# A change to a kernel

A Trainium2 kernel in raw Bass. Each change is traced through the code before it is run; then its result is given, and at the end why.

## The inputs

From the reference program:

~~~python
kernel_name = 'mk_hybrid_d1_jaxref_r4_53d7ef'
~~~

The reference program's inputs, by name, type and shape:

~~~text
L0_attn_a_X: float32 [2, 2048, 256]
L0_attn_a_ln1_w: float32 [2, 256]
L0_attn_a_ln1_b: float32 [2, 256]
L0_attn_a_ln2_w: float32 [2, 256]
L0_attn_a_ln2_b: float32 [2, 256]
L0_attn_a_WQ: float32 [2, 8, 256, 32]
L0_attn_a_WK: float32 [2, 8, 256, 32]
L0_attn_a_WV: float32 [2, 8, 256, 32]
L0_attn_a_gn_w: float32 [2, 256]
L0_attn_a_gn_b: float32 [2, 256]
L0_attn_a_WG: float32 [2, 256, 256]
L0_attn_a_WO: float32 [2, 256, 256]
L0_attn_a_ffn_w1: float32 [2, 256, 1024]
L0_attn_a_ffn_b1: float32 [2, 1024]
L0_attn_a_ffn_w2: float32 [2, 1024, 256]
L0_attn_a_ffn_b2: float32 [2, 256]
L0_attn_b_Wq: float32 [256, 256]
L0_attn_b_Wk: float32 [64, 256]
L0_attn_b_Wv: float32 [64, 256]
L0_attn_b_Wo: float32 [256, 256]
L0_attn_b_q_gain: float32 [16]
L0_attn_b_pair_mix: float32 [8, 2, 2]
L0_ffn_w_up: float32 [1024, 256]
L0_ffn_w_down: float32 [256, 1024]
~~~

## The kernel

This version passes the check below. Parts that the changes do not touch are left out, as marked.

~~~python
from contextlib import ExitStack
import numpy as np
import concourse.bass as bass
from concourse import mybir
F32 = mybir.dt.float32
F32R = mybir.dt.float32r
BF16 = mybir.dt.bfloat16
ALU = mybir.AluOpType
ACT = mybir.ActivationFunctionType
AX = mybir.AxisListType
P = 128
D = 256
KD = D // P
FF = 1024
MF = FF // P
B, S = 2, 2048
L = 2
T = B * S
NT = T // P
TB = 4
NB = NT // TB
BT = TB * P
EPS = 1e-5
# ... lines 24 to 29 left out
def skewed(eng, body, n, first=1, last=1):
# ... lines 31 to 41 left out
def high_half(nc, job):
    src, hi, _ = job
# ... lines 44 to 47 left out
def at_third(idx):
    return isinstance(idx, int) and idx == 3
def last_block(b):
    return isinstance(b, int) and b == NB
def final_block(b):
    return isinstance(b, int) and b == NB - 1
def after_last(b):
    return isinstance(b, int) and b > NB
def at_start(idx):
# ... lines 57 to 63 stand in the diff
        def sb(n, shape, dt=F32):
            return c.enter_context(nc.sbuf_tensor(f"{name}_{n}", shape, dt))
        own_sems = []
        def sem(n):
            own_sems.append(nc.alloc_semaphore(f"{name}_{n}"))
            return own_sems[-1]
        def bank(n):
            return c.enter_context(nc.psum_tensor(f"{name}_{n}", [P, BT], F32))
        stats = sb("stats", [P, TB, 6])
        work = sb("scale_work", [P, 3, TB])
        powers = sb("powers", [P, 3, TB])
        xn, xt, xt_hi, xt_lo, mv, scale = lane
        h = sb("h", [P, R, BT])
        h_hi = sb("h_hi", [P, R, BT], F32R)
        h_lo = sb("h_lo", [P, R, BT], F32R)
        if ternary:
            table_set = sb("table_set", [P, 1])
            h_sq = sb("h_sq", [P, MF + 2, BT])
            sq_sums = sb("sq_sums", [P, P])
            ones = sb("ones", [P, SEG])
            ms = sb("mean_square", [P, TB])
            rms = sb("rms", [P, 2, TB])
            inv_rms = sb("inv_rms", [P, 2, TB])
            sqp = bank("sqp")
            tp = [bank("tp0")] * KD
        else:
            tp = [bank(f"tp{k}") for k in range(KD)]
        if values is not None:
            v_sums = sb("v_weight_sums", [P, KD, H])
        if make_ternary:
            h_dump = sb("abs_weights", [P, 2 * BT])
            below = sb("below", [P, BT])
# ... lines 96 to 98 left out
            all_ones = sb("all_ones", [P, P])
        if window is not None:
            mixed = sb("mixed", [P, 2, 2, D])
        if first_input is not None:
            x_in = sb("x_in", [P, 2, TB, D])
        hp = [bank(f"hp{k}") for k in range(2)]
        yp = [[bank(f"yp{k}{s}") for s in range(2)] for k in range(2)]
        pool_waited, dve_waited = sem("pool_waited"), sem("dve_waited")
        prefetched = sem("prefetched")
        hi_done = sem("hi_done")
        v_cleared = sem("v_cleared")
        v_summed, v_centred = sem("v_summed"), sem("v_centred")
# ... lines 111 to 123 left out
        added = sem("added")
# ... lines 125 to 140 left out
        y_full = sem("y_full")
        y_done = sem("y_done")
        in_loaded = [sem(f"in_loaded{k}") for k in range(2)]
# ... lines 144 to 149 stand in the diff
        TOTAL = NB + (next_norm is not None)
        MEASURED = TOTAL + (next_norm == "ternary")
        KNOWN = 2 if ready else 0
        BEGUN = 2 if begun else 1
        at_first, at_second = (3, 5) if ternary else (1, 4)
# ... lines 155 to 184 left out
        def to_do(b):
            return live(b, NB) and not done(b)
# ... lines 187 to 189 left out
        def _(sp):
# ... lines 191 to 227 left out
            if loads:
                sp.wait_ge(prefetched, 16 * len(loads))
        @block.gpsimd
        def _(pool):
            if retired:
                nc.clear_and_free_semaphores(retired)
# ... lines 234 to 237 left out
            pool.wait_ge(powers_set, 4 if ternary else 3)
            if make_ternary:
                nc.gpsimd.memset(all_ones[:, :], 1.0).then_inc(ones_set, 1)
            if ready:
                pool.sem_inc(work_done, KNOWN * (5 if ternary else 1))
# ... lines 243 to 252 left out
            def window_gain():
                gain = window["gain"]
                pool.wait_ge(prefetched, 16 * len(loads))
                nc.gpsimd.memset(gain[:, WH:WH + WKV], 1.0)
                apart(pool, pool_waited)
                nc.gpsimd.tensor_scalar(gain[:, 0:WH], gain[:, 0:WH], WD ** -0.5, None, ALU.mult).then_inc(gain_set, 1)
            def first_head_scales():
# ... lines 260 to 265 left out
                nc.gpsimd.tensor_tensor(rms[:, 2, :], rms[:, 1, :], window["gain"][:, :], ALU.mult).then_inc(head_scaled, 1)
# ... lines 267 to 280 left out
            def scales(b, k):
# ... lines 282 to 288 left out
                nc.gpsimd.tensor_scalar(work[:, 0, :], mv[:, k, :, 1], EPS, None, ALU.add).then_inc(work_done, 1)
# ... lines 290 to 292 left out
            def squared_scales(b, k):
# ... lines 294 to 297 left out
                nc.gpsimd.tensor_scalar(work[:, 0, :], var, EPS, None, ALU.add).then_inc(work_done, 1)
# ... lines 299 to 311 left out
            def plain_scale(b, k):
# ... lines 313 to 315 left out
                nc.gpsimd.tensor_scalar(work[:, 0, :], mv[:, k, :, 1], EPS, None, ALU.add).then_inc(work_done, 1)
# ... lines 317 to 333 left out
            def add_squares(b, m, par):
# ... lines 335 to 338 left out
                nc.gpsimd.tensor_tensor(both, both, h_sq[:, m + 1, :], ALU.add).then_inc(sq_added, 1)
            def rows_rms(b):
# ... lines 341 to 345 left out
                nc.gpsimd.tensor_scalar(rms[:, 1, :], rms[:, 0, :], 1e-8, None, ALU.add).then_inc(rms_work, 1)
# ... lines 347 to 352 stand in the diff
                    for t in range(TB):
                        last = nc.gpsimd.tensor_tensor(blk[:, t, :], blk[:, t, :], x_in[:, k % 2, t, :], ALU.add)
# ... lines 355 to 357 left out
                for t in range(TB):
                    last = nc.gpsimd.tensor_tensor(blk[:, t, :], blk[:, t, :], out_bias[:, :], ALU.add)
                last.then_inc(added, 1)
# ... lines 361 to 399 left out
        def _(dve):
# ... lines 401 to 442 left out
            def residual(b, k):
# ... lines 444 to 446 left out
                dve.wait_ge(inv_done if ternary else added, b + 1)
                for s in range(2):
                    dve.wait_ge(y_full, 2 * b + s + 1)
                    if not ternary:
                        two = rows(b, 2 * s, 2)
                        nc.vector.tensor_tensor(two, yp[k][s][:, :].rearrange("p (t d) -> p t d", t=2), two, ALU.add
                                                ).then_inc(y_done, 1)
                        continue
                    for t in (2 * s, 2 * s + 1):
                        one = rows(b, t).rearrange("p o d -> p (o d)")
# ... lines 457 to 462 stand in the diff
                nc.vector.tensor_reduce(v_sums[:, :, :], vw, axis=AX.X, op=ALU.add).then_inc(v_summed, 1)
                dve.wait_ge(v_summed, 1)
                for j in range(KD):
                    last = nc.vector.scalar_tensor_tensor(
                        out=vw[:, j, :, :], in0=v_sums[:, j, :].unsqueeze(2).to_broadcast([P, H, HD]),
                        scalar=-1.0 / HD, in1=vw[:, j, :, :], op0=ALU.mult, op1=ALU.add)
# ... lines 469 to 487 left out
            def mix_weights(step):
                wo, mix, out_hi, out_lo = window["wo"], window["mix"], window["out_hi"], window["out_lo"]
                for a in range(2):
                    if step == 0:
                        if a == 0:
                            dve.wait_ge(prefetched, 16 * len(loads))
                        nc.vector.tensor_scalar(mixed[:, 0, a, :], wo[:, 0, :], mix[:, 0, a:a + 1], None, ALU.mult
                                                ).then_inc(mix_first, 1)
                    if step == 1:
                        dve.wait_ge(mix_first, a + 1)
                        nc.vector.scalar_tensor_tensor(out=mixed[:, 1, a, :], in0=wo[:, 1, :],
                                                       scalar=mix[:, 1, a:a + 1], in1=mixed[:, 0, a, :],
                                                       op0=ALU.mult, op1=ALU.add).then_inc(mix_whole, 1)
# ... lines 501 to 507 left out
            def first_square_sums():
                dve.wait_ge(v_cleared, 1)
                dve.wait_ge(sq_done, 1)
                nc.vector.tensor_reduce(window["sq_sum"][:, :], window["sq"][:, :, :],
                                        axis=AX.X, op=ALU.add).then_inc(sq_sum_done, 1)
# ... lines 513 to 528 left out
            def first_pad():
                heads, rot = WH + WKV, window["rot"]
                dve.wait_ge(rot_done, 1)
                nc.vector.tensor_tensor(rot[:, 0, :, :], rot[:, 0, :, :], rot[:, 1, :, :], ALU.add).then_inc(rot_sum_done, 1)
# ... lines 533 to 564 left out
                    nc.vector.tensor_copy(window["masks"][:, v_, :, cols].rearrange("p h (u m) -> p h u m", u=PAIRS),
                                          window["win_masks"][:, 2 if c_ else v_, :, :].unsqueeze(2).to_broadcast(
                                              [P, 2, PAIRS, P]))
                if g == 3 and window is not None and m == 5:
                    nc.vector.tensor_copy(window["ident_b"][:, :, :], window["win_masks"][:, 3, :, :])
                if g == 3 and window is not None and m == 6:
                    nc.vector.tensor_copy(window["ident_r"][:, :], ident[:, :])
            def body(i):
                for k in range(2):
                    g = 2 * i + k
                    b = g - 2
                    for m in range(MF):
# ... lines 577 to 590 left out
                        if 1 <= m < 3 and unmeasured(g):
                            statistics(g, 2 * m - 2)
# ... lines 593 to 599 stand in the diff
                        if isinstance(g, int):
                            for_next_stage(step_of(g), m)
            if ready:
                dve.sem_inc(xt_ready, KD * BEGUN)
                dve.sem_inc(stats_done, KNOWN * TB)
                dve.sem_inc(mv_done, KNOWN)
                dve.sem_inc(xn_done, BEGUN)
# ... lines 607 to 612 stand in the diff
            def hidden(b, m):
                act.wait_ge(h_full, MF * b + m + 1)
                at_least(act, h_ready, MF * b + m - R + 1)
                if m == R - 1:
                    at_least(act, y_full, 2 * b)
# ... lines 618 to 624 left out
                nc.scalar.activation(h_hi[:, m % R, :], hp[m % 2][:, :], fn, bias=bias).then_inc(h_read, 1)
# ... lines 626 to 632 left out
            def inputs(b, j, k):
                act.wait_ge(tp_full, KD * b + j + 1)
                at_least(act, h_full, MF * (b - 1))
                if ternary:
                    nc.scalar.activation(xt_hi[:, k, j, :], tp[j][:, :], ACT.Copy).then_inc(xt_read, 1)
# ... lines 638 to 647 left out
            def sums_out(b):
                act.wait_ge(sums_full, b + 1)
                at_least(act, ms_full, b)
                nc.scalar.activation(sq_sums[:, :], sqp[:, 0:P], ACT.Copy, scale=1.0 / FF).then_inc(sums_moved, 1)
            def first_raw(n):
# ... lines 653 to 657 left out
                nc.scalar.activation(window["raw"][:, n, :], tp[0][:, 0:(WH + 2 * WKV) * WD], ACT.Copy).then_inc(raw_done, 1)
            def for_next_stage(g, m):
# ... lines 660 to 664 left out
                if g == 3 and m == 0 and halves:
                    act.wait_ge(prefetched, 16 * len(loads))
# ... lines 667 to 670 left out
                if g == 2 and m >= 4 and make_ternary:
                    if m == 4:
                        act.wait_ge(prefetched, 16 * len(loads))
                    else:
                        act.wait_ge(w_summed, m - 4)
                    j, half = m // 2 - 2, m % 2
# ... lines 677 to 704 left out
        def _(pe):
            up_passes = [(xt_hi, w) for w in up] + [(xt_lo, up[0])]
            down_passes = [(h_hi, w) for w in down] + [(h_lo, down[0])]
            def up_product(b, m, k):
# ... lines 709 to 712 left out
                for n, (j, x, w) in enumerate(todo):
                    last = nc.tensor.matmul(hp[m % 2][:, :], w[:, j, m * P:(m + 1) * P], x[:, k, j, :],
                                            start=(n == 0), stop=(n == len(todo) - 1))
                last.then_inc(h_full, 1)
            def down_product(b, m, k, between=None):
# ... lines 718 to 723 stand in the diff
                    for n, (x, w) in enumerate(down_passes):
                        last_pass = n == len(down_passes) - 1
                        last = nc.tensor.matmul(yp[k][t // 2][:, (t % 2) * D:(t % 2 + 1) * D],
# ... lines 727 to 729 left out
                    if m == MF - 1 and t % 2 == 1:
                        last.then_inc(y_full, 1)
# ... lines 732 to 774 left out
            def transpose_sums(b):
                pe.wait_ge(sums_moved, b + 1)
                nc.tensor.transpose(sqp[:, 0:P], sq_sums[:, :], ident[:, :]).then_inc(ms_full, 1)
            def first_project(n):
# ... lines 779 to 781 left out
                qkv = window["qkv"]
# ... lines 783 to 793 left out
            def made_before():
                if ready:
                    pe.sem_inc(tp_full, KD * BEGUN)
                if begun:
                    pe.sem_inc(h_full, MF)
                    pe.sem_inc(h_used, MF - 1)
                    pe.sem_inc(y_full, 2)
# ... lines 801 to 832 left out
H, HD = 8, 32
HG = 4
NG = H // HG
CPB = S // BT
def retention_tables():
    half = HD // 2
# ... lines 839 to 842 left out
    up = vec[None, :] ** power
# ... lines 844 to 848 left out
    rotary = np.stack([cos, sin], 1).reshape(S // P, P, 2, 2, HD).transpose(1, 0, 2, 3, 4)
    gamma = 1.0 - np.exp(np.linspace(np.log(1.0 / 32), np.log(1.0 / 128), H))
    p = np.arange(P, dtype=np.float64)[:, None]
    decay = np.repeat(gamma, HD)[None, :] ** -p
    group_eps = EPS * gamma[None, :] ** (-2.0 * p)
    row = np.arange(P)
    carry = np.stack([dup(vec)[row % HD] * gamma[HG * j + row // HD] ** P for j in range(NG)], 1)
    own = row[:, None] // HD == row[None, :] // HD
    state = carry[:, :, None] * own[:, None, :]
    causal = (row[None, :] >= row[:, None]).astype(np.float64)
    return {k: np.ascontiguousarray(v, np.float32) for k, v in
            dict(rotary=rotary, decay=decay, group_eps=group_eps, carry=carry, state_decay=state,
                 causal=causal).items()}
def retention(nc, name, X, ident, lane, *, qkv, gate, out_w, norm, gn, rotary, decay, group_eps, carry, state_decay,
              causal, next_up, next_down, next_bias, scratch, loads=(), halves=(), next_norm=None, first=None, retired=()):
    with ExitStack() as c:
        def sb(n, shape, dt=F32):
            return c.enter_context(nc.sbuf_tensor(f"{name}_{n}", shape, dt))
        own_sems = []
        def sem(n):
            own_sems.append(nc.alloc_semaphore(f"{name}_{n}"))
            return own_sems[-1]
# ... lines 871 to 877 left out
        minus_half = sb("minus_half", [P, 2 * H])
# ... lines 879 to 887 left out
        gt = sb("gate", [P, 2, KD, BT])
# ... lines 889 to 892 left out
        rstd = sb("rstd", [P, 2 * H])
        yt = sb("yt", [P, KD, HT])
        gy_hi = sb("gy_hi", [P, KD, HT], F32R)
        gy_lo = sb("gy_lo", [P, KD, HT], F32R)
        tr = [c.enter_context(nc.psum_tensor(f"{name}_tr{k}", [P, BT], F32)) for k in range(2)]
        pj = [c.enter_context(nc.psum_tensor(f"{name}_pj{k}", [P, BT], F32)) for k in range(2)]
        sc = c.enter_context(nc.psum_tensor(f"{name}_sc", [P, HG, BT], F32))
        yp, kv, back, vp = (sc[:, h, HT:2 * HT] for h in range(HG))
        R = 4
        h, h_hi, h_lo = scratch
        hp = (pj[0], tr[0])
        next_y = (sc[:, 3, :], sc[:, 1, :])
        next_tp = (sc[:, 0, :], sc[:, 2, :])
        next_scaled, next_xn_done, next_tp_full = sem("next_scaled"), sem("next_xn_done"), sem("next_tp_full")
        next_xt_read, h_full, h_read = sem("next_xt_read"), sem("h_full"), sem("h_read")
        h_ready, h_used, next_y_full = sem("h_ready"), sem("h_used"), sem("next_y_full")
# ... lines 909 to 913 left out
        x_loaded = [sem(f"x_loaded{k}") for k in range(NB)] if first is not None else []
# ... lines 915 to 920 stand in the diff
        mv_done = sem("mv_done")
# ... lines 922 to 942 left out
        y_full = sem("y_full")
# ... lines 944 to 960 left out
        NH = NT // 2
        AHEAD = 2 * TB
        HALVES = {(1, 5): 0, (1, 6): 1, (1, 7): 2, (N, 1): 3, (N, 2): 4, (N, 3): 5, (N, 5): 6, (N, 6): 7}
        block = c.enter_context(nc.Block(no_gpsimd_drain=True))
# ... lines 965 to 967 left out
        def rows(i, at, t, n=1):
# ... lines 969 to 974 left out
        def _(sp):
            if first is not None:
                for t in range(TB):
                    sp.dma_start(X[:, t, :], first["x"][P * t:P * (t + 1), :]).then_inc(tile_loaded[t], 16)
# ... lines 979 to 991 left out
            sp.wait_ge(prefetched, 16 * len(loads))
        @block.gpsimd
        def _(pool):
            if retired:
                nc.clear_and_free_semaphores(retired)
            nc.gpsimd.memset(minus_half[:, :], -0.5).then_inc(consts_set, 1)
# ... lines 998 to 1005 left out
            def scales(b, at):
# ... lines 1007 to 1012 left out
                nc.gpsimd.tensor_scalar(work[:, 0, kinds - 1, :], var, EPS, None, ALU.add).then_inc(eps_added, 1)
# ... lines 1014 to 1029 left out
            def first_scale(b):
                pool.wait_ge(mv_done, b + 1)
                apart(pool, pool_waited)
                nc.gpsimd.tensor_scalar(work[:, 0, 0, :], mv[:, b, :, 1], 1.0 if first is None else 1.0 + EPS,
                                        EPS if first is None else EPS * EPS, ALU.mult, ALU.add).then_inc(eps_added, 1)
# ... lines 1035 to 1037 left out
            def scale_in_place(b):
                apart(pool, pool_waited)
                nc.gpsimd.tensor_scalar(work[:, 0, 1, :], mv[:, b, :, 1], EPS, None, ALU.add).then_inc(eps_added, 1)
# ... lines 1041 to 1050 left out
            def second_scale():
# ... lines 1052 to 1055 left out
                nc.gpsimd.tensor_scalar(work[:, 0, 0, :], mv[:, 1, :, 1], EPS, None, ALU.add).then_inc(eps_added, 1)
# ... lines 1057 to 1059 left out
            def rotary_sum(n, at):
                pool.wait_ge(qk_read, n + 1)
                r, whole_ = at % 2, qk[:, at % TB, :, :, :]
                nc.gpsimd.tensor_tensor(whole_, whole_, qk_sin[:, r, :, :, :], ALU.add).then_inc(qk_done, 1)
            def group_rstd(q, at):
                pool.wait_ge(var_done, q + 1)
                at_least(pool, yn_done, q)
                nc.gpsimd.tensor_tensor(rstd[:, :], sums[:, 1, :], minus_half[:, :], ALU.pow).then_inc(rstd_done, 1)
# ... lines 1068 to 1071 left out
            def gated(q, at):
                pool.wait_ge(yt_read, q + 1)
                half = at % 2
# ... lines 1075 to 1101 left out
        def _(dve):
            def centre_values():
                vw = first["values"].rearrange("p k (h d) -> p k h d", h=H)
                dve.wait_ge(qkv_loaded, 16)
                nc.vector.tensor_reduce(v_sums[:, :, :], vw, axis=AX.X, op=ALU.add).then_inc(v_summed, 1)
# ... lines 1107 to 1157 left out
            def masked(n, at):
# ... lines 1159 to 1161 left out
                else:
                    dve.wait_ge(y_full, n)
# ... lines 1164 to 1168 left out
            def values(n, at):
                dve.wait_ge(v_full, n + 1)
                at_least(dve, y_full, n - 1)
                nc.vector.tensor_tensor(v[:, at % 2, :, :].rearrange("p h d -> p (h d)"), vp, decay[:, :], ALU.mult
                                        ).then_inc(v_done, 1)
            def next_state(n, at):
# ... lines 1175 to 1177 left out
                nc.vector.tensor_tensor(state_in[:, :, :], kv[:, 0:NG * HD].rearrange("p (j e) -> p j e", j=NG),
                                        own_state[:, par, :, :], ALU.add).then_inc(in_done, 1)
# ... lines 1180 to 1186 left out
            def square_sums(q):
                dve.wait_ge(sq_done, q + 1)
                at_least(dve, rstd_done, q)
                nc.vector.tensor_reduce(sums[:, 0, :], y_sq[:, :, :].rearrange("p t (h d) -> p (t h) d", h=H),
                                        axis=AX.X, op=ALU.add).then_inc(sq_sum_done, 1)
# ... lines 1192 to 1226 left out
            def hidden_low(m):
                dve.wait_ge(h_read, m + 1)
# ... lines 1229 to 1239 stand in the diff
                square_sums(NH - 2)
                gated_low(NH - 3)
# ... lines 1242 to 1253 left out
                residual(NH - 1, i, NH - 1 - 4 * i)
                next_input_low(0)
# ... lines 1256 to 1262 stand in the diff
                    return
                if fresh(b) or (after_last(b) and i == N):
# ... lines 1265 to 1269 left out
            def body(i):
# ... lines 1271 to 1273 left out
                for k in range(U):
# ... lines 1275 to 1321 left out
                    if isinstance(i, int) and (i, k) in HALVES:
                        dve.wait_ge(hi_done, HALVES[i, k] + 1)
                        low_half(nc, halves[HALVES[i, k]])
            if first is None:
# ... lines 1326 to 1331 stand in the diff
            def normalise(b, i, at):
                act.wait_ge(scale_done, b + 1)
# ... lines 1334 to 1362 left out
            def gates(b, m, at):
                act.wait_ge(g_full, KD * b + m + 1)
                at_least(act, gy_done, 2 * (b - 1))
                nc.scalar.activation(gt[:, at % 2, m, :], pj[1][:, :], ACT.Silu).then_inc(g_done, 1)
            def columns_out(n, at):
                act.wait_ge(y_full, n + 1)
# ... lines 1369 to 1392 left out
            def hidden(m):
# ... lines 1394 to 1398 left out
                nc.scalar.activation(h_hi[:, m % R, :], hp[m % 2][:, :], ACT.Silu, bias=bias).then_inc(h_read, 1)
# ... lines 1400 to 1430 left out
            def next_high(i, k):
                if isinstance(i, int) and (i, k) in HALVES:
                    act.wait_ge(prefetched, 16 * len(loads))
                    high_half(nc, halves[HALVES[i, k]]).then_inc(hi_done, 1)
            def body(i):
# ... lines 1436 to 1438 left out
                for k in range(U):
# ... lines 1440 to 1446 left out
                    if t % 2 == 0:
                        half = (k - AHEAD - 4) // 2
# ... lines 1449 to 1455 left out
                        half = (k - AHEAD - 6) // 2
# ... lines 1457 to 1466 left out
                    else:
# ... lines 1468 to 1479 left out
                        half = (k - AHEAD - 5) // 2
# ... lines 1481 to 1504 left out
        def _(pe):
# ... lines 1506 to 1516 left out
            def project_heads(n, b, at):
# ... lines 1518 to 1523 left out
                three(pj[0][:, :], tokens(at), lambda a, j: qkv[a][:, j, 0:2 * D], KD if halved else None
                      ).then_inc(qk_full, 1)
# ... lines 1526 to 1531 stand in the diff
            def gate_product(b, m, g, at):
# ... lines 1533 to 1551 left out
            def transpose_heads(n, at):
                pe.wait_ge(qk_done, n + 1)
                at_least(pe, tq_done, n)
                for f in range(2):
                    for j in range(NG):
                        col = (f * NG + j) * P
                        last = nc.tensor.transpose(
                            tr[0][:, col:col + P],
# ... lines 1560 to 1565 stand in the diff
                at_least(pe, y_moved, n - 1)
                at_least(pe, in_done, n - 1)
                at_least(pe, y_done, n - 1)
                for j in range(NG):
                    for h in range(HG):
                        strip = slice(HD * h, HD * (h + 1))
                        last = nc.tensor.matmul(sc[:, h, j * P:(j + 1) * P], qkt[strip, at % 2, 1, j, :],
                                                qkt[strip, at % 2, 0, j, :], start=True, stop=True)
                last.then_inc(sc_full, 1)
            def chunk_out(n, at):
# ... lines 1576 to 1598 left out
                last.then_inc(y_full, 1)
# ... lines 1600 to 1644 left out
            def down_product(m):
                pe.wait_ge(h_ready, m + 1)
                passes = [(h_hi, next_down[0]), (h_hi, next_down[1]), (h_lo, next_down[0])]
                for t in range(TB):
# ... lines 1649 to 1653 left out
                    if m == MF - 1 and t % 2 == 1:
                        last.then_inc(next_y_full, 1)
# ... lines 1656 to 1693 left out
            def body(i):
# ... lines 1695 to 1697 left out
                for k in range(U):
# ... lines 1699 to 1717 left out
                    else:
                        half = (k - AHEAD - 7) // 2
                        if live(4 * i + half, NH):
                            out_product(4 * i + half)
                        half = (k - AHEAD - 5) // 2
# ... lines 1723 to 1732 left out
WH, WKV, WD = 16, 4, 16
# ... lines 1734 to 1738 left out
def window_tables():
    half = WD // 2
# ... lines 1741 to 1747 left out
    own, before = np.where(m <= n, 0.0, MASKED), np.where(m > n, 0.0, MASKED)
    none = np.full((P, WIN), MASKED)
    kinds = [np.concatenate(x, 1) for x in ((own, none), (own, before), (before, own))]
    kinds.append(np.tile(np.eye(WIN), (2, 2)))
    at = (np.arange(P) % SEG)[:, None] + SEG * np.arange(WIN // SEG)[None, :]
    mask = np.stack([kind[at] for kind in kinds], 1)
    return {"win_rotary": np.ascontiguousarray(tab, np.float32), "win_masks": mask.astype(np.float32)}
def window_attention(nc, name, X, ident, lane, *, qkv, out_w, gain, win_rotary, masks, ident_b, ident_r, minus_half,
                     padded, kt, v_odd, v_even, raw, sq, sq_sum, rms, rot, retired=()):
    R = 4
    with ExitStack() as c:
        def sb(n, shape, dt=F32):
            return c.enter_context(nc.sbuf_tensor(f"{name}_{n}", shape, dt))
        own_sems = []
        def sem(n):
            own_sems.append(nc.alloc_semaphore(f"{name}_{n}"))
            return own_sems[-1]
        NH = WH + WKV
# ... lines 1766 to 1771 left out
        next_xn, _, lane_hi, lane_lo, next_mv, next_scale = lane
# ... lines 1773 to 1780 left out
        y_cols = sb("y_cols", [P, NC * PAIRS, P])
        inv = sb("inv", [P, 2, NC * PAIRS * WKV])
        yn = sb("yn", [P, NC, PAIRS * WKV * WD])
        yt_hi = sb("yt_hi", [P, 2, NC, WIN], F32R)
        yt_lo = sb("yt_lo", [P, 2, NC, WIN], F32R)
        sc = c.enter_context(nc.psum_tensor(f"{name}_sc", [P, WKV, BT], F32))
        wide = c.enter_context(nc.psum_tensor(f"{name}_wide", [P, BT], F32))
        tp = c.enter_context(nc.psum_tensor(f"{name}_tp", [P, BT], F32))
        pj = c.enter_context(nc.psum_tensor(f"{name}_pj", [P, BT], F32))
        tr = c.enter_context(nc.psum_tensor(f"{name}_tr", [P, BT], F32))
        pool_waited, dve_waited = sem("pool_waited"), sem("dve_waited")
        powers_set = sem("powers_set")
        next_stats_done, next_mv_done, next_work_done, next_scale_done, next_xn_done, next_tp_full, next_hi_done = (
            sem(f"next_{n}") for n in ("stats_done", "mv_done", "work_done", "scale_done", "xn_done", "tp_full", "hi_done"))
        stats_done = sem("stats_done")
# ... lines 1796 to 1824 left out
        y_full = sem("y_full")
# ... lines 1826 to 1838 left out
        block = c.enter_context(nc.Block(no_gpsimd_drain=True))
# ... lines 1840 to 1863 left out
        def _(pool):
            if retired:
                nc.clear_and_free_semaphores(retired)
# ... lines 1867 to 1876 left out
            def next_scales():
# ... lines 1878 to 1880 left out
                nc.gpsimd.tensor_scalar(next_work[:, 0, :], var, EPS, None, ALU.add).then_inc(next_work_done, 1)
# ... lines 1882 to 1895 left out
            def norm_scale(n, k):
# ... lines 1897 to 1899 left out
                nc.gpsimd.tensor_scalar(work[:, :], mv[:, k % 2, 1:2], EPS, None, ALU.add).then_inc(eps_added, 1)
# ... lines 1901 to 1903 left out
            def values(n, k):
                r = k % R
                pool.wait_ge(raw_done, n + 1)
                at_least(pool, y_full, n - 1)
                v_cols = raw[:, k % 2, NH * WD:QKV].rearrange("p (g d) -> p g d", g=WKV)
                apart(pool, pool_waited)
                nc.gpsimd.tensor_copy(v_odd[:, r, :, 0:WD], v_cols).then_inc(v_work, 1)
                pool.wait_ge(v_work, 2 * n + 1)
                apart(pool, pool_waited)
                nc.gpsimd.tensor_copy(v_even[0:WIN, r, :, 0:WD], v_cols[0:WIN]).then_inc(v_work, 1)
                pool.wait_ge(v_work, 2 * n + 2)
                apart(pool, pool_waited)
                nc.gpsimd.tensor_copy(v_even[WIN:P, (r + 2) % R, :, 0:WD], v_cols[WIN:P]).then_inc(v_done, 1)
                pool.wait_ge(v_done, n + 1)
            def head_scales(n):
# ... lines 1919 to 1923 left out
                nc.gpsimd.tensor_tensor(rms[:, 2, :], rms[:, 1, :], gain[:, :], ALU.mult).then_inc(rms_done, 1)
# ... lines 1925 to 1950 left out
        def _(dve):
# ... lines 1952 to 1955 left out
            for ready in (rot_done, rot_sum_done):
                dve.sem_inc(ready, 1)
            for ready in (stats_done, mv_done, xn_done):
                dve.sem_inc(ready, TB)
# ... lines 1960 to 2126 left out
        def _(act):
# ... lines 2128 to 2225 left out
        def _(pe):
# ... lines 2227 to 2263 left out
            def transpose_keys(n, k):
# ... lines 2265 to 2267 left out
                nc.tensor.transpose(tr[:, D:D + P], padded[:, k % 2, 2 * PAIRS, :, :].rearrange("p g d -> p (g d)"),
                                    ident[:, :]).then_inc(tk_full, 1)
# ... lines 2270 to 2316 left out
            def weighted(n, k):
# ... lines 2318 to 2330 left out
                last.then_inc(y_full, 1)
# ... lines 2332 to 2345 left out
            def out_product(n):
# ... lines 2347 to 2352 left out
                three(pj[:, 0:D], lambda a, j: ys[a][:, j, :, :].rearrange("p c n -> p (c n)"),
                      lambda b, j: out_w[b][:, j, :]).then_inc(wo_full, 1)
# ... lines 2355 to 2413 left out
def hybrid_block(nc, d, out):
    x_blocks = d["x"].rearrange("(b q) d -> b q d", q=BT)
    out_blocks = out.rearrange("(b q) d -> b q d", q=BT)
    with nc.cleanup_on_exit(), ExitStack() as ctx:
        def sb(n, shape, dt=F32, at=ctx):
            return at.enter_context(nc.sbuf_tensor(n, shape, dt))
        def pair(n, shape, at):
            return [sb(f"{n}_{half}", shape, F32R, at) for half in ("hi", "lo")]
        def whole(t):
            return t[tuple(slice(None) for _ in t.shape)]
        X = sb("X", [P, NT, D])
        staging = sb("staging", [P, 2 * KD * FF])
        kept = {n: sb(f"c_{n}", list(d[n].shape)) for n in ("ident", "ln1", "ln2", "gn", "b1", "b2")}
        ident = kept["ident"]
        xn = sb("xn", [P, TB, D])
        xt = sb("xt", [P, KD, BT])
        xt_hi = sb("xt_hi", [P, 2, KD, BT], F32R)
        xt_lo = sb("xt_lo", [P, 2, KD, BT], F32R)
        lane = (xn, xt, xt_hi, xt_lo, sb("mean_var", [P, 2, TB, 2]), sb("scale", [P, 2, TB]))
        up_t = sb("up_ternary", [P, KD, FF], F32R)
        down_t = sb("down_ternary", [P, MF, D], F32R)
# ... lines 2435 to 2446 left out
        win_stage, at = {}, 0
# ... lines 2448 to 2457 left out
        with ExitStack() as c:
            tabs = {n: sb(n, list(d[n].shape), at=c)
                    for n in ("rotary", "decay", "group_eps", "carry", "state_decay", "causal")}
            qkv = pair("qkv", [P, KD, 3 * D], c)
            gate = pair("gate", [P, KD, D], c)
            out_w = pair("out_w", [P, KD, D], c)
            up = pair("up", [P, KD, FF], c)
            down = pair("down", [P, MF, D], c)
# ... lines 2466 to 2474 left out
            values = [st[0][0][:, :, 2 * D:3 * D] for st in ret_stages]
            early = [(whole(kept[n]), d[n]) for n in ("ident", "ln1")]
            tables = [(whole(t), d[n]) for n, t in (*tabs.items(), *kept.items()) if n not in ("ident", "ln1")]
            flat = "p k n -> p (k n)"
            make_ternary = [(st[0].rearrange(flat), whole(t).rearrange(flat))
                            for st, t in zip(ternary_stages, (up_t, down_t))]
            for_hidden = (staging[:, 0:4 * BT].rearrange("p (r n) -> p r n", n=BT),
                          up_t[:, :, :].rearrange("p k (r n) -> p (k r) n", n=BT),
                          down_t[:, :, :].rearrange("p (r m) n -> p r (m n)", r=4))
            used = ()
            for layer in range(L):
                last = layer == L - 1
                used = retention(nc, f"ret{layer}", X, ident, lane, qkv=qkv, gate=gate, out_w=out_w,
                          norm=kept["ln1"][:, layer], gn=kept["gn"][:, layer], loads=ffn_stages[layer],
                          halves=ffn_halves[layer], next_norm=kept["ln2"][:, layer],
                          next_up=up, next_down=down, next_bias=kept["b1"][:, layer], scratch=for_hidden,
                          retired=used, first=None if layer else dict(x=d["x"], early=early, weights=ret_stages[0], tables=tables,
                                                        halves=ret_halves[0], values=values[0]), **tabs)
                used = ffn(nc, f"ffn{layer}", X, ident, lane, retired=used, up=up, down=down, norm=kept["ln2"][:, layer],
                    hidden_bias=kept["b1"][:, layer], out_bias=kept["b2"][:, layer],
                    first_input=x_blocks if last else None,
# ... lines 2496 to 2502 stand in the diff
        gain = staging[:, gain_at:gain_at + WH + WKV]
        NH = WH + WKV
        for_window = dict(masks=sb("win_masks", [P, 2, 2, NC * PAIRS * P], BF16), ident_b=sb("win_ident_b", [P, 2, P], BF16),
                          ident_r=sb("win_ident_r", [P, P], F32R), minus_half=sb("win_minus_half", [P, NH]),
                          padded=sb("win_padded", [P, 2, NH // WKV, WKV, SEG]), kt=sb("win_kt", [P, 4, 4, WIN]),
# ... lines 2508 to 2514 stand in the diff
                        rotary=win_stage["win_rotary"][0], **for_window),
            next_norm="window")
        used = window_attention(nc, "wa", X, ident, lane, retired=used, qkv=win_qkv, out_w=win_out, gain=gain,
                         win_rotary=win_stage["win_rotary"][0], **for_window)
        ffn(nc, "ternary_ffn1", X, ident, lane, retired=used, up=(up_t,), down=(down_t,), out_dram=out_blocks)
def lay_out(i):
    def get(n):
        return np.asarray(i[n])
    def a(n):
# ... lines 2524 to 2532 left out
    return dict(
        x=a("X").reshape(T, D),
        ln1=on_partitions(a("ln1_w"), a("ln1_b")),
        ln2=on_partitions(a("ln2_w"), a("ln2_b")),
        gn=on_partitions(a("gn_w"), a("gn_b")),
# ... lines 2538 to 2546 left out
        ident=np.eye(P, dtype=np.float32),
# ... lines 2548 to 2560 left out
~~~

## The check

Each version is built for the chip and then run in the instruction-level simulator with its race detector on. The run must end, and the outputs must be finite and agree with the reference within bounds. A version can fail by a data race, a semaphore race, a deadlock, NaN or inf, wrong values, a read of memory that it has not written, or a refusal by the build. The simulator fills memory that was never written with NaN and refuses most reads of bytes that still belong to an earlier tile. The race detector takes semaphore waits and drains, with what follows from them, as order. Queue order serves between TensorE's matmuls and transposes, except in the row-tile case below; on another engine it does not order a compute instruction's write after an earlier compute instruction's read, whatever the distance. It also counts as data races, when nothing orders them, two engines on one PSUM bank and 32-partition quadrant, reads included; two matmuls from different row tiles of one tiling mode into one bank and quadrant; and two Pool instructions in which different Q7 cores both read or both write the same 16 partitions, the cores being counted from each operand's start partition. A wait on an engine's compute instruction covers its earlier compute instructions. Most reads of SBUF or PSUM bytes last written under another tensor's name are refused, padding included.

## Change 1, to the kernel above

~~~diff
--- before.py
+++ after.py
@@ -57,7 +57,7 @@
     return isinstance(idx, int) and idx == 0
 def ffn(nc, name, X, ident, lane, *, up, down, norm=None, hidden_bias=None, out_bias=None,
         first_input=None, out_dram=None, loads=(), halves=(), values=None, make_ternary=(), window=None,
-        next_norm=None, ready=True, begun=False, retired=()):
+        next_norm=None, ready=True, begun=False, retired=(), owed=None):
     ternary = norm is None
     R = 4
     with ExitStack() as c:
@@ -144,6 +144,8 @@
         stored = [sem(f"stored{k}") for k in range(2)]
         stored_last = [sem(f"stored_last{t}") for t in range(TB)]
         bias_in = sem("bias_in")
+        owed_done = sem("owed_done")
+        OWED = {"begun": ((yp[1][1], 0), (yp[0][1], 2)), "last": ((yp[1][0], NT - TB), (yp[1][1], NT - TB + 2))}
         N = NB // 2
         YD = TB if ternary else 2
         block = c.enter_context(nc.Block(no_gpsimd_drain=True))
@@ -347,6 +349,8 @@
             def add_constants(b, i, k):
                 pool.wait_ge(xn_done, b + 1)
                 blk = rows(b, 0, TB)
+                if owed is not None and at_start(b):
+                    pool.wait_ge(owed_done, 2)
                 if first_input is not None:
                     pool.wait_ge(in_loaded[k % 2], 16 * (i + k // 2 + 1))
                     apart(pool, pool_waited)
@@ -457,6 +461,14 @@
                         nc.vector.scalar_tensor_tensor(out=one, in0=yp[k][s][:, (t % 2) * D:(t % 2 + 1) * D],
                                                        scalar=inv_rms[:, k, t:t + 1], in1=one,
                                                        op0=ALU.mult, op1=ALU.add).then_inc(y_done, 1)
+            def owed_residual():
+                for out, t in OWED[owed]:
+                    two = X[:, t:t + 2, :]
+                    nc.vector.tensor_tensor(two, out[:, :].rearrange("p (t d) -> p t d", t=2), two, ALU.add
+                                            ).then_inc(owed_done, 1)
+            def last_sums_left():
+                dve.wait_ge(added, NB)
+                dve.wait_ge(y_full, 2 * NB)
             def centre_values():
                 vw = values.rearrange("p k (h d) -> p k h d", h=H)
                 dve.wait_ge(prefetched, 16 * len(loads))
@@ -593,7 +605,9 @@
                             statistics(g, 2 * m - 1)
                             if m == 2:
                                 aggregate(g, k)
-                        if m == 3 and not ternary and to_do(b - 1):
+                        if m == 3 and not ternary and final_block(b - 1):
+                            last_sums_left()
+                        elif m == 3 and not ternary and to_do(b - 1):
                             residual(b - 1, 1 - k)
                         if m == 5 and ternary and live(b - 1, NB):
                             mean_square(b - 1)
@@ -607,6 +621,8 @@
             if begun:
                 dve.sem_inc(h_ready, MF)
                 dve.sem_inc(y_done, YD)
+            if owed is not None:
+                owed_residual()
             skewed(dve, body, N, first=3 if begun else 2, last=2)
         @block.scalar
         def _(act):
@@ -718,6 +734,8 @@
                 pe.wait_ge(h_ready, MF * b + m + 1)
                 if m == 0:
                     at_least(pe, y_done, YD * (b - 1))
+                    if owed is not None and isinstance(b, int) and b == 1:
+                        pe.wait_ge(owed_done, 2)
                 for t in range(TB):
                     if t == TB // 2 and between is not None:
                         between()
@@ -915,6 +933,7 @@
         tile_loaded = [sem(f"tile_loaded{t}") for t in range(TB)] if first is not None else []
         rotary_loaded, first_scaled, gate_loaded = sem("rotary_loaded"), sem("first_scaled"), sem("gate_loaded")
         x_done = sem("x_done")
+        owed_done = sem("owed_done")
         pool_waited, dve_waited = sem("pool_waited"), sem("dve_waited")
         consts_set = sem("consts_set")
         stats_done = sem("stats_done")
@@ -1229,11 +1248,12 @@
                 at_least(dve, h_used, m - R + 1)
                 nc.vector.tensor_tensor(h_lo[:, m % R, :], h[:, m % R, :], h_hi[:, m % R, :].bitcast(F32), ALU.subtract
                                         ).then_inc(h_ready, 1)
-            def next_residual():
-                for s in range(2):
-                    dve.wait_ge(next_y_full, s + 1)
-                    two = X[:, 2 * s:2 * s + 2, :]
-                    nc.vector.tensor_tensor(two, next_y[s].rearrange("p (t d) -> p t d", t=2), two, ALU.add)
+            def owed_residual():
+                for half in (1, 0):
+                    at = NT - TB + 2 * half
+                    two = X[:, at:at + 2, :]
+                    nc.vector.tensor_tensor(two, sc[:, 2 + half, :].rearrange("p (t d) -> p t d", t=2), two, ALU.add
+                                            ).then_inc(owed_done, 1)
             def drain(i):
                 next_state(NT - 2, NT - 2)
                 masked(NT - 1, NT - 1)
@@ -1256,7 +1276,7 @@
                 next_input_low(1)
                 hidden_low(6)
                 hidden_low(7)
-                next_residual()
+                dve.wait_ge(next_y_full, 2)
             def next_statistics(i, k):
                 b, t = 2 * i + k // TB, k % TB
                 if at_start(i) and k >= TB:
@@ -1326,6 +1346,7 @@
                 dve.sem_inc(xt_ready, KD)
                 dve.sem_inc(stats_done, TB)
                 dve.sem_inc(mv_done, 1)
+                owed_residual()
             skewed(dve, body, N, first=2, last=2)
         @block.scalar
         def _(act):
@@ -1526,6 +1547,8 @@
             def project_values(n, at):
                 if at_start(n) and first is not None:
                     pe.wait_ge(own_lo_done, 3)
+                if at_start(n) and first is None:
+                    pe.wait_ge(owed_done, 1)
                 at_least(pe, v_done, n)
                 at_least(pe, pr_done, n - 1)
                 three(vp, tokens(at), lambda a, j: qkv[a][:, j, 2 * D:3 * D]).then_inc(v_full, 1)
@@ -1560,6 +1583,8 @@
                             qk[:, at % TB, f, HG * j:HG * (j + 1), :].rearrange("p h d -> p (h d)"), ident[:, :])
                 last.then_inc(tq_full, 1)
             def scores(n, at):
+                if at_start(n) and first is None:
+                    pe.wait_ge(owed_done, 2)
                 pe.wait_ge(tq_done, n + 1)
                 pe.wait_ge(v_done, n + 1)
                 at_least(pe, pr_done, n)
@@ -2496,7 +2521,7 @@
                     loads=ternary_stages if last else ret_stages[layer + 1],
                     halves=() if last else ret_halves[layer + 1], values=None if last else values[layer + 1],
                     make_ternary=make_ternary if last else (),
-                    next_norm="ternary" if last else kept["ln1"][:, layer + 1], begun=True)
+                    next_norm="ternary" if last else kept["ln1"][:, layer + 1], begun=True, owed="begun")
         win_qkv = pair("win_qkv", [P, KD, (WH + 2 * WKV) * WD], ctx)
         win_out = pair("win_out", [P, 2, D], ctx)
         gain_at = sum(int(np.prod(win_stage[n][1].shape[1:])) for n in ("win_wqkv", "win_wo", "pair_mix"))
@@ -2508,7 +2533,7 @@
                           v_odd=sb("win_v_odd", [P, 4, WKV, SEG]), v_even=sb("win_v_even", [P, 4, WKV, SEG]),
                           raw=sb("win_raw", [P, 2, (WH + 2 * WKV) * WD]), sq=sb("win_sq", [P, NH, WD + 1]),
                           sq_sum=sb("win_sq_sum", [P, NH]), rms=sb("win_rms", [P, 3, NH]), rot=sb("win_rot", [P, 2, NH, WD]))
-        used = ffn(nc, "ternary_ffn0", X, ident, lane, retired=used, up=(up_t,), down=(down_t,), loads=list(win_stage.values()),
+        used = ffn(nc, "ternary_ffn0", X, ident, lane, retired=used, owed="last", up=(up_t,), down=(down_t,), loads=list(win_stage.values()),
             halves=[(win_stage["win_wqkv"][0][:, j, :], win_qkv[0][:, j, :], win_qkv[1][:, j, :]) for j in range(KD)],
             window=dict(wo=win_stage["win_wo"][0], mix=win_stage["pair_mix"][0], out_hi=win_out[0],
                         out_lo=win_out[1], gain=gain, win_masks=win_stage["win_masks"][0], qkv=win_qkv,
~~~

### Trace

1. The hunks, in order.
- `ffn` gains the argument `owed`.
- New semaphore `owed_done`; table `OWED` pairs `yp` banks with rows of `X`: "begun" uses `yp[1][1]` for rows 0-1 and `yp[0][1]` for rows 2-3; "last" uses `yp[1][0]` for rows 28-29 and `yp[1][1]` for rows 30-31.
- Pool `add_constants` waits `owed_done >= 2` at `b == 0`.
- DVE `owed_residual` reads those banks and adds into `X`; `last_sums_left` only waits on `added` and `y_full`.
- In a non-ternary `ffn`, `residual` of block `NB - 1 = 7` gives way to `last_sums_left`.
- `owed_residual()` is called before `skewed`.
- PE `down_product` waits `owed_done >= 2` at `b == 1`, `m == 0`.
- `retention` gains its own `owed_done`.
- `next_residual` is removed; a new `owed_residual` reads `sc[:, 3, :]`, then `sc[:, 2, :]`, into `X` rows 30-31 and 28-29.
- `drain` ends on `dve.wait_ge(next_y_full, 2)`.
- `owed_residual()` is called when `first is None` (`ret1`).
- `project_values` waits `owed_done >= 1` and `scores` waits `owed_done >= 2` at `n == 0`.
- `ffn0` and `ffn1` get `owed="begun"`; `ternary_ffn0` gets `owed="last"`.

2. Sizes. T = 4096, NT = 32, NB = 8, BT = 512. Each `bank` is `[128, 512]` fp32, 2048 bytes per partition, one bank. No SBUF or PSUM is added; each `ffn` and `retention` call allocates one more semaphore. The total number of live semaphores cannot be formed from the printed lines.

3. Bank positions, assuming each function allocates upward from bank 0 after the previous `ExitStack` has freed its tensors (the allocator is not printed).
- `retention`: `tr0`=0, `tr1`=1, `pj0`=2, `pj1`=3, `sc`=4..7.
- Non-ternary `ffn`: `tp0`=0, `tp1`=1, `hp0`=2, `hp1`=3, `yp00`=4, `yp01`=5, `yp10`=6, `yp11`=7.
- Ternary `ffn`: `sqp`=0, one `tp0`=1, then the same 2..7.

4. Do the addresses line up? `next_y = (sc[:, 3, :], sc[:, 1, :])` puts rows 0-1 in bank 7 and rows 2-3 in bank 5. `OWED["begun"]` reads `yp[1][1]` (bank 7) for t = 0 and `yp[0][1]` (bank 5) for t = 2: a match. Block 7 of a non-ternary `ffn` has k = 1, so its sums lie in `yp10` (bank 6, rows 28-29) and `yp11` (bank 7, rows 30-31). In `ret1`, half 1 reads `sc[:, 3, :]` (bank 7) into `at = 30`, half 0 reads `sc[:, 2, :]` (bank 6) into `at = 28`; `OWED["last"]` names banks 6 and 7 for the same rows. Physically the right bytes are addressed in all three cases.

5. Who writes those bytes, and under which name? In `ret0`, `down_product(m)` accumulates the next stage's block 0 and ends with `last.then_inc(next_y_full, 1)`; the destination lines are left out, but the removed `next_residual` read the result as `next_y[s]`, slices of the tensor `ret0_sc`. The new first reader is in `ffn0`: `nc.vector.tensor_tensor(two, out[:, :].rearrange(...), two, ALU.add)` with `out = yp[1][1]`, allocated as `nc.psum_tensor(f"{name}_{n}", ...)`, that is `ffn0_yp11`, a different tensor.

6. Does anything write `ffn0_yp11` before that read? The call stands ahead of `skewed(dve, body, N, ...)`, preceded in the printed lines only by `sem_inc` calls, and carries no wait. The printed writer of `yp` is PE `down_product`. With `begun=True`, `made_before` credits block 0 by `pe.sem_inc(y_full, 2)` without matmuls into `yp`. Block 1 (k = 1) is the first to write `yp[1][*]`, and it is now held by `pe.wait_ge(owed_done, 2)`, so it comes strictly after both owed reads. `yp[0][1]` is first written by block 2, later still on the PE queue. Hence at the read, bank 7 was last written as `ret0_sc`, on every schedule. The check refuses most reads of bytes last written under another tensor's name. This refusal meets the first `owed_residual` instruction of `ffn0`.

7. Can something in `ret0` fail earlier? There `first` is set, so the new waits in `project_values` and `scores` are not emitted and `owed_residual` is not called; `owed_done` stays at 0 with no waiter. The removed block held two waits, `next_y_full >= 1` and `>= 2`; the second is kept, so the DVE still ends after the last PE group. Dropping two writes of `X` and two PSUM reads removes accesses only. `ret0` runs through.

8. Is the cross-stage read ordered? `dve.wait_ge(next_y_full, 2)` at the end of `drain` waits on the last matmul, and a wait on an engine's compute instruction covers its earlier compute instructions, so the PE writes to banks 7 and 5 precede the DVE read. The removed adds carried no semaphore and were followed by other engines' use of those rows in the next block, which suggests ordering at the boundary but does not prove it.

9. Operand legality. Each new `tensor_tensor` has one PSUM input, fp32, and one SBUF input; the Trainium skill, page "PSUM — Partial Sum Buffer", allows a VectorE instruction at most one tensor input from PSUM. Shapes are `[128, 2, 256]` on both sides. The build has no ground to refuse them.

10. Semaphore counts. `owed_done` receives two increments from the DVE alone, with no wait in front, so waits for 1 and 2 are reachable and unambiguous; no cycle forms. In `ret1`, the first increment follows the read of bank 7, which holds `vp = sc[:, 3, HT:2 * HT]`, the target of `project_values`; `scores` writes all four `sc` banks and waits for 2. Skipping `residual(7)` leaves `y_done` at 14 instead of 16; `down_product` needs at most `YD * (7 - 1) = 12`. Other `y_done` waits may stand in omitted lines. `last_sums_left` waits for `added >= 8` and `y_full >= 16`, the values `residual(7, 1)` waited for.

11. Remaining places. `ret1` reads `ret1_sc` banks last written as `ffn0_yp10` and `ffn0_yp11`; `ffn1` reads `ffn1_yp11` and `ffn1_yp01` over bytes written as `ret1_sc`; `ternary_ffn0` reads its own `yp` names over bytes written as `ffn1_yp1*`. All three repeat the fault of step 6 later. In `ternary_ffn0` the wait sits at `b == 1` only, and block 0 writes `yp[0][*]`, banks 4 and 5, which the owed reads do not touch. The `isinstance` tests require `b - 1 == 7` and `b == 1` to fall in peeled trips; `first` and `last` of the PE loop are left out, and any gap there would show as a race or wrong sum no earlier than the owed read.

12. Weighing. The read of `ffn0_yp11` over bytes written as `ret0_sc` is certain on every schedule, since the only writer under the new name is forced behind it, and it comes at the very start of `ffn0`. Possible races at the block boundary, or in rolled loops that rest on unseen lines, rank below it. The forecast is a refused read of memory that still holds another tensor's data.

Verdict before the run: it reads memory that it has not written, or goes out of bounds (chance of passing: 4 in 100).

### Result

The version read memory that it had not written, or went out of bounds.

~~~text
RuntimeError: Attempt to read data for psum tensor ffn0_yp11 (id: 13) accessed memory that's potentially conflicting with
  - ret0_sc (line 917, 
~~~

## Trying a fix

Step 6 of the trace found this fault: the read named ffn0_yp11 meets bytes that ret0_sc wrote; the message is cut after line 917. The four sum banks need one tensor that outlives the stages, which also mends the ret1, ffn1 and ternary_ffn0 reads of step 11.

~~~diff
--- before.py
+++ after.py
@@ -56,5 +56,5 @@
 def at_start(idx):
     return isinstance(idx, int) and idx == 0
-def ffn(nc, name, X, ident, lane, *, up, down, norm=None, hidden_bias=None, out_bias=None,
+def ffn(nc, name, X, ident, lane, *, sum_banks, up, down, norm=None, hidden_bias=None, out_bias=None,
         first_input=None, out_dram=None, loads=(), halves=(), values=None, make_ternary=(), window=None,
         next_norm=None, ready=True, begun=False, retired=(), owed=None):
@@ -103,5 +103,5 @@
             x_in = sb("x_in", [P, 2, TB, D])
         hp = [bank(f"hp{k}") for k in range(2)]
-        yp = [[bank(f"yp{k}{s}") for s in range(2)] for k in range(2)]
+        yp = [[sum_banks[:, 2 * k + s, :] for s in range(2)] for k in range(2)]
         pool_waited, dve_waited = sem("pool_waited"), sem("dve_waited")
         prefetched = sem("prefetched")
@@ -878,5 +878,5 @@
             dict(rotary=rotary, decay=decay, group_eps=group_eps, carry=carry, state_decay=state,
                  causal=causal).items()}
-def retention(nc, name, X, ident, lane, *, qkv, gate, out_w, norm, gn, rotary, decay, group_eps, carry, state_decay,
+def retention(nc, name, X, ident, lane, *, sum_banks, qkv, gate, out_w, norm, gn, rotary, decay, group_eps, carry, state_decay,
               causal, next_up, next_down, next_bias, scratch, loads=(), halves=(), next_norm=None, first=None, retired=()):
     with ExitStack() as c:
@@ -915,5 +915,5 @@
         tr = [c.enter_context(nc.psum_tensor(f"{name}_tr{k}", [P, BT], F32)) for k in range(2)]
         pj = [c.enter_context(nc.psum_tensor(f"{name}_pj{k}", [P, BT], F32)) for k in range(2)]
-        sc = c.enter_context(nc.psum_tensor(f"{name}_sc", [P, HG, BT], F32))
+        sc = sum_banks
         yp, kv, back, vp = (sc[:, h, HT:2 * HT] for h in range(HG))
         R = 4
@@ -1778,5 +1778,5 @@
     mask = np.stack([kind[at] for kind in kinds], 1)
     return {"win_rotary": np.ascontiguousarray(tab, np.float32), "win_masks": mask.astype(np.float32)}
-def window_attention(nc, name, X, ident, lane, *, qkv, out_w, gain, win_rotary, masks, ident_b, ident_r, minus_half,
+def window_attention(nc, name, X, ident, lane, *, sum_banks, qkv, out_w, gain, win_rotary, masks, ident_b, ident_r, minus_half,
                      padded, kt, v_odd, v_even, raw, sq, sq_sum, rms, rot, retired=()):
     R = 4
@@ -1809,5 +1809,5 @@
         yt_hi = sb("yt_hi", [P, 2, NC, WIN], F32R)
         yt_lo = sb("yt_lo", [P, 2, NC, WIN], F32R)
-        sc = c.enter_context(nc.psum_tensor(f"{name}_sc", [P, WKV, BT], F32))
+        sc = sum_banks
         wide = c.enter_context(nc.psum_tensor(f"{name}_wide", [P, BT], F32))
         tp = c.enter_context(nc.psum_tensor(f"{name}_tp", [P, BT], F32))
@@ -2448,4 +2448,5 @@
             return t[tuple(slice(None) for _ in t.shape)]
         X = sb("X", [P, NT, D])
+        sum_banks = ctx.enter_context(nc.psum_tensor("sum_banks", [P, 4, BT], F32))
         staging = sb("staging", [P, 2 * KD * FF])
         kept = {n: sb(f"c_{n}", list(d[n].shape)) for n in ("ident", "ln1", "ln2", "gn", "b1", "b2")}
@@ -2510,5 +2511,5 @@
             for layer in range(L):
                 last = layer == L - 1
-                used = retention(nc, f"ret{layer}", X, ident, lane, qkv=qkv, gate=gate, out_w=out_w,
+                used = retention(nc, f"ret{layer}", X, ident, lane, sum_banks=sum_banks, qkv=qkv, gate=gate, out_w=out_w,
                           norm=kept["ln1"][:, layer], gn=kept["gn"][:, layer], loads=ffn_stages[layer],
                           halves=ffn_halves[layer], next_norm=kept["ln2"][:, layer],
@@ -2516,5 +2517,5 @@
                           retired=used, first=None if layer else dict(x=d["x"], early=early, weights=ret_stages[0], tables=tables,
                                                         halves=ret_halves[0], values=values[0]), **tabs)
-                used = ffn(nc, f"ffn{layer}", X, ident, lane, retired=used, up=up, down=down, norm=kept["ln2"][:, layer],
+                used = ffn(nc, f"ffn{layer}", X, ident, lane, sum_banks=sum_banks, retired=used, up=up, down=down, norm=kept["ln2"][:, layer],
                     hidden_bias=kept["b1"][:, layer], out_bias=kept["b2"][:, layer],
                     first_input=x_blocks if last else None,
@@ -2534,5 +2535,5 @@
                           raw=sb("win_raw", [P, 2, (WH + 2 * WKV) * WD]), sq=sb("win_sq", [P, NH, WD + 1]),
                           sq_sum=sb("win_sq_sum", [P, NH]), rms=sb("win_rms", [P, 3, NH]), rot=sb("win_rot", [P, 2, NH, WD]))
-        used = ffn(nc, "ternary_ffn0", X, ident, lane, retired=used, owed="last", up=(up_t,), down=(down_t,), loads=list(win_stage.values()),
+        used = ffn(nc, "ternary_ffn0", X, ident, lane, sum_banks=sum_banks, retired=used, owed="last", up=(up_t,), down=(down_t,), loads=list(win_stage.values()),
             halves=[(win_stage["win_wqkv"][0][:, j, :], win_qkv[0][:, j, :], win_qkv[1][:, j, :]) for j in range(KD)],
             window=dict(wo=win_stage["win_wo"][0], mix=win_stage["pair_mix"][0], out_hi=win_out[0],
@@ -2540,7 +2541,7 @@
                         rotary=win_stage["win_rotary"][0], **for_window),
             next_norm="window")
-        used = window_attention(nc, "wa", X, ident, lane, retired=used, qkv=win_qkv, out_w=win_out, gain=gain,
+        used = window_attention(nc, "wa", X, ident, lane, sum_banks=sum_banks, retired=used, qkv=win_qkv, out_w=win_out, gain=gain,
                          win_rotary=win_stage["win_rotary"][0], **for_window)
-        ffn(nc, "ternary_ffn1", X, ident, lane, retired=used, up=(up_t,), down=(down_t,), out_dram=out_blocks)
+        ffn(nc, "ternary_ffn1", X, ident, lane, sum_banks=sum_banks, retired=used, up=(up_t,), down=(down_t,), out_dram=out_blocks)
 def lay_out(i):
     def get(n):
~~~

Writer and reader now share the name sum_banks, and sum_banks[:, 2 * k + s, :] keeps the pairing of banks with rows. Each stage still totals eight banks: four shared and four of its own. What remains is a race or deadlock that the refusal hid: left-out loop lines may leave b == 1 in a rolled trip, or may count on the y_done increments that the skipped residual no longer gives. The printed waits look complete, so passing is likelier than not. Chance of passing: 76 in 100.

The patched version passed the check.

The pass confirms that one live tensor for the four sum banks removes the refusal, and that no hidden second fault fails the check; the patched version was not run on a chip. The patch removes the dependence on freed names and on the allocator, and adds no wait. If the allocator had already given each pair of names the same bank, the program issues the same instructions in the same order, and the patch only quiets the check. It gives up no deferred add; it holds four banks through every stage. The forecast's doubts about left-out loop lines were guesses, and the pass settles them for the check. The sharing with `window_attention` was not tested alone.

## Why change 1 failed

The deciding rule is the check's: most reads of SBUF or PSUM bytes last written under another tensor's name are refused. In the original kernel `next_residual` read these sums inside `retention`, under the writer's name and while its tensor was still allocated.

Likely only the checker objects: the Trainium skill, page "PSUM — Partial Sum Buffer", states that PSUM data persists until overwritten, and `dve.wait_ge(next_y_full, 2)` orders the read. This holds if the allocator gave each pair of names the same bank (not run on a chip).

The trace in hindsight. Step 6 decided it, on the names set down in step 5. Step 3 rested on an assumed allocator; the message confirms only that the two tensors it names overlap, and the patched version no longer needs the assumption, since both sides index the same tensor. Step 5 inferred the writer's destination, whose lines are left out, from the removed `next_residual`, which the message supports by naming the tensor. The later cross-name reads of step 11, in `ret1`, `ffn1` and `ternary_ffn0`, vanish with the shared tensor. The doubts in steps 8, 10 and 11 about block boundaries, omitted `y_done` waits and peeled trips are settled for the check: the patched version passes, and its patch changes no wait.

To carry over. When a change moves the read of a result in PSUM or SBUF from the function that wrote it into a later function, check that writer and reader address it through one tensor that stays allocated across both; at matching addresses under two separately allocated names, most reads are still refused.
